# A change to a kernel

A Trainium2 kernel in raw Bass. Each change is traced through the code before it is run; then its result is given, and at the end why.

## The inputs

From the reference program:

~~~python
kernel_name = 'mk_xattn_ffn_d1_seqx_r8_2a81ad'
~~~

The reference program's inputs, by name, type and shape:

~~~text
x: float32 [128, 64, 128]
ctx_1024: float32 [128, 64, 128]
L0_xattn_Wq: float32 [128, 128]
L0_xattn_bq: float32 [128]
L0_xattn_Wk: float32 [128, 128]
L0_xattn_bk: float32 [128]
L0_xattn_Wv: float32 [128, 128]
L0_xattn_bv: float32 [128]
L0_ffn_W_router: float32 [8, 128]
L0_ffn_b_router: float32 [8]
L0_ffn_experts_inter: float32 [8, 128, 512]
L0_ffn_experts_out: float32 [8, 512, 128]
~~~

## The kernel

This version passes the check below. Parts that the changes do not touch are left out, as marked.

~~~python
import concourse.bass as bass
from concourse import mybir
from contextlib import ExitStack
F32 = mybir.dt.float32
F32R = mybir.dt.float32r
BF16 = mybir.dt.bfloat16
I32 = mybir.dt.int32
U32 = mybir.dt.uint32
ALU = mybir.AluOpType
ACT = mybir.ActivationFunctionType
AX = mybir.AxisListType
P = 128
BATCHES, SEQ, D = 128, 64, 128
HEADS, HD = 16, 8
EXPERTS, INNER, TOP_K = 8, 512, 2
TOKENS = BATCHES * SEQ
CAPACITY = -(-TOKENS * 5 // (EXPERTS * 4))
TILES = TOKENS // P
G = 4
CHUNKS = TILES // G
TOK = G * P
SLOTS = EXPERTS * CAPACITY
SLOT_TILES = CAPACITY // P
ROW_GATE, ROW_TOKEN, ROW = D, D + EXPERTS, D + EXPERTS + 8
NO_SLOT = 16384
LN_EPS, L2_EPS = 1e-5, 1e-12
RING = 4
ROWS_RING = 8
PLACES_RING = 4
IT = INNER // P
UNITS = [(0, 1), (1, 1)] + [(c, 2) for c in range(2, CHUNKS, 2)]
LAST = len(UNITS) - 1
DUO = 2 * G
PAIR = 2
GROUPS = SLOT_TILES // PAIR
ALL_GROUPS = EXPERTS * GROUPS
PG = PAIR * P
STEPS = range(-1, CHUNKS + 3)
def valid(chunk):
    return 0 <= chunk < CHUNKS
def after(engine, sem, number):
    if number >= 0:
        engine.wait_ge(sem, number + 1)
def unit_of(chunk):
    return chunk if chunk < 2 else chunk // 2 + 1
def scatters(u):
    return UNITS[u][1] * G * TOP_K
def may_be_full(u):
    return UNITS[u][0] * TOK * TOP_K >= SLOTS
def first_half(s):
    return next((u for u, (first, number) in enumerate(UNITS) if first + number + 1 == s), None)
def second_half(s):
    return first_half(s - 1)
def tiles(u):
    first, number = UNITS[u]
    return slice(first % 2 * G, first % 2 * G + number * G)
class Local:
    def __init__(self, engine, sem):
        self.engine, self.sem, self.count, self.named = engine, sem, 0, {}
    def add(self, instruction, name=None):
        instruction.then_inc(self.sem, 1)
        self.count += 1
        self.named[name] = self.count
    def wait(self, name=None):
        self.engine.wait_ge(self.sem, self.named[name] if name else self.count)
def build(nc, x, ctx_t, wq_t, bq, wkv_t, bkv, wr_t, br, w_in, w_out, out, slots):
    with ExitStack() as stack:
        def sb(name, shape, dt=F32):
            return stack.enter_context(nc.sbuf_tensor(name, shape, dt))
        def sem(name):
            return stack.enter_context(nc.semaphore(name))
# ... lines 72 to 86 left out
        before = sb("before", [P, P], BF16)
        ones = sb("ones", [P, P], BF16)
        iota8 = sb("iota8", [P, EXPERTS])
        slot_no = sb("slot_no", [P, SLOT_TILES])
        token_no = sb("token_no", [P, TILES], I32)
        zeros = sb("zeros", [P, D])
        x_sb = sb("x_sb", [P, RING, G, D])
        ct_sb = sb("ct_sb", [P, RING, TOK])
        rows = sb("rows", [P, ROWS_RING, G, ROW])
        xn = sb("xn", [P, 2, G, D])
        xnt = sb("xnt", [P, TOK])
        qt = sb("qt", [P, 2, TOK])
        kvb = sb("kvb", [P, 2, G, 2, D])
        sq = sb("sq", [P, G, 2, D])
# ... lines 101 to 103 left out
        state = sb("state", [P, 2, G, D])
        x1t = sb("x1t", [P, TOK])
        sums = sb("sums", [P, 2, 2, G, 6])
        mean_var = sb("mean_var", [P, 2, 2, G, 2])
        std = sb("std", [P, 2, G])
        inv = sb("inv", [P, ROWS_RING, 2, G])
        shift = sb("shift", [P, 2, G])
        scaled = sb("scaled", [P, DUO, EXPERTS])
# ... lines 112 to 123 left out
        earlier = sb("earlier", [P, 2, EXPERTS], BF16)
# ... lines 125 to 127 left out
        place_f = sb("place_f", [P, DUO, TOP_K])
        fewest = sb("fewest", [1, LAST + 1], I32)
        place_no = sb("place_no", [P, PLACES_RING, DUO * TOP_K], I32)
        wi_sb = sb("wi_sb", [P, 2, INNER])
        wo_sb = sb("wo_sb", [P, 2, IT * D])
        wi_hi = sb("wi_hi", [P, 2, INNER], F32R)
        wi_lo = sb("wi_lo", [P, 2, INNER], F32R)
        wo_hi = sb("wo_hi", [P, 2, IT * D], F32R)
        wo_lo = sb("wo_lo", [P, 2, IT * D], F32R)
        xg = sb("xg", [P, 2, SLOT_TILES, ROW])
        gate = sb("gate", [P, 2, SLOT_TILES])
        filled = sb("filled", [P, EXPERTS, SLOT_TILES], U32)
        token = sb("token", [P, EXPERTS, SLOT_TILES], I32)
        xgt_hi = sb("xgt_hi", [P, 2, PG], F32R)
        xgt_lo = sb("xgt_lo", [P, 2, PG], F32R)
        hid_hi = sb("hid_hi", [P, 2, IT * PG], F32R)
        hid_lo = sb("hid_lo", [P, 2, IT * PG], F32R)
        yt = sb("yt", [P, 2, PG])
        y_sb = sb("y_sb", [P, 2, SLOT_TILES, D])
        ps0, ps1, ps2, ps3 = [stack.enter_context(nc.psum_tensor(f"ps{i}", [P, 1024], F32)) for i in range(4)]
        ps_kv = ps0[:, :].rearrange("p (g a d) -> p g a d", g=G, a=2)
# ... lines 149 to 155 left out
        def turned(t):
            e, g = t // GROUPS, t % GROUPS
            u = e * (GROUPS + 1) + g + (g >= 2)
            return ps2[:, 512 * (u % 2):512 * (u % 2) + PG]
        def centred(e):
            return ps0[:, 0:INNER] if e == 0 else ps2[:, 0:INNER]
        small_loaded = sem("small_loaded")
        kv_consts_loaded = sem("kv_consts_loaded")
        bias_loaded = sem("bias_loaded")
        consts_made = sem("consts_made")
        x_loaded = [sem(f"x_loaded{b}") for b in range(RING)]
        ct_loaded = [sem(f"ct_loaded{b}") for b in range(RING)]
        rows_sent = [sem(f"rows_sent{u}") for u in range(LAST + 1)]
        x1_stored = [sem(f"x1_stored{b}") for b in range(ROWS_RING)]
        dummies_stored = sem("dummies_stored")
        x_normed, x_turned, xnt_made = map(sem, ("x_normed", "x_turned", "xnt_made"))
        kv_projected, q_projected, qt_made = map(sem, ("kv_projected", "q_projected", "qt_made"))
        kv_copied, kv_squared, kv_rooted, norms_ready, kn_made = map(
            sem, ("kv_copied", "kv_squared", "kv_rooted", "norms_ready", "kn_made"))
        bias_ready, wr_turned, wr_ready = map(sem, ("bias_ready", "wr_turned", "wr_ready"))
        state_summed, state_made, attended, x1_made = map(
            sem, ("state_summed", "state_made", "attended", "x1_made"))
        x1_turned, x1t_made, logits_ready = map(sem, ("x1_turned", "x1t_made", "logits_ready"))
        var_ready, std_ready, scales_ready = map(sem, ("var_ready", "std_ready", "scales_ready"))
        shift_ready, exp_ready, routed_ready, earlier_ready, rank_ready, rank_taken, place_ready = map(
            sem, ("shift_ready", "exp_ready", "routed_ready", "earlier_ready", "rank_ready", "rank_taken", "place_ready"))
        last_summed, last_counted, all_summed, slots_ready = map(
            sem, ("last_summed", "last_counted", "all_summed", "slots_ready"))
        pads_cleared = sem("pads_cleared")
        dve_order = sem("dve_order")
        pool_order = sem("pool_order")
        weights_loaded = [sem(f"weights_loaded{b}") for b in range(2)]
        xg_begun = [sem(f"xg_begun{b}") for b in range(2)]
        xg_loaded = [sem(f"xg_loaded{b}") for b in range(2)]
        wi_centred, weights_high, weights_low = map(sem, ("wi_centred", "weights_high", "weights_low"))
        gates_made = sem("gates_made")
        rows_added = [sem(f"rows_added{b}") for b in range(2)]
        group_turned, xgt_high, xgt_low, up_done, hid_high, hid_low = map(
            sem, ("group_turned", "xgt_high", "xgt_low", "up_done", "hid_high", "hid_low"))
        yt_made, y_turned, down_done, y_made = map(sem, ("yt_made", "y_turned", "down_done", "y_made"))
        x_c = x.rearrange("(c g p) d -> c p g d", g=G, p=P)
        out_c = out[0:TOKENS, :].rearrange("(c g p) d -> c p g d", g=G, p=P)
        slots_e = slots.rearrange("(e j p) r -> e p j r", e=EXPERTS, p=P)
        def norms_of(s):
            return slice(0 if valid(s + 1) else 1, 2 if valid(s - 2) else 1)
        block = stack.enter_context(nc.Block())
        @block.sync
        def _(sp):
            def load(c):
                if not valid(c):
                    return
                if c >= RING:
                    after(sp, x1_made, c - RING)
                    after(sp, kv_projected, c - RING)
                sp.dma_start(ct_sb[:, c % RING, :], ctx_t[:, c * TOK:(c + 1) * TOK]).then_inc(ct_loaded[c % RING], 16)
                sp.dma_start(x_sb[:, c % RING], x_c[c]).then_inc(x_loaded[c % RING], 16)
            def store(c):
                if not valid(c):
                    return
                after(sp, x1_made, c)
                sp.dma_start(out_c[c], rows[:, c % ROWS_RING, :, 0:D]).then_inc(x1_stored[c % ROWS_RING], 16)
            def load_weights(e):
                par = e % 2
                sp.dma_start(wi_sb[:, par, :], w_in[e]).then_inc(weights_loaded[par], 16)
                sp.dma_start(wo_sb[:, par, :].rearrange("p (t h) -> p t h", t=IT),
                             w_out[e].rearrange("(t p) h -> p t h", p=P)).then_inc(weights_loaded[par], 16)
            def load_slots(e):
                par = e % 2
                sp.dma_start(xg[:, par, 0:PAIR, :], slots_e[e][:, 0:PAIR, :]).then_inc(xg_begun[par], 16)
                sp.dma_start(xg[:, par, PAIR:SLOT_TILES, :], slots_e[e][:, PAIR:SLOT_TILES, :]) \
                    .then_inc(xg_loaded[par], 16)
            sp.dma_start(wkv_sb[:, :], wkv_t).then_inc(kv_consts_loaded, 16)
            sp.dma_start(ct_sb[:, 0, :], ctx_t[:, 0:TOK]).then_inc(ct_loaded[0], 16)
            sp.dma_start(bkv_sb[:, :], bkv.rearrange("(a d) -> a d", a=1).broadcast_to([P, 2 * D])) \
                .then_inc(bias_loaded, 16)
            sp.dma_start(br_sb[:, :], br.rearrange("(a d) -> a d", a=1).broadcast_to([P, EXPERTS])) \
                .then_inc(small_loaded, 16)
            for s in STEPS:
                load(s + 2)
                store(s - 1)
                if s == 2:
                    sp.wait_ge(pads_cleared, 1)
                    sp.dma_start(out[TOKENS:TOKENS + P, :], zeros[:, :]).then_inc(dummies_stored, 16)
                    for e in range(2):
                        load_weights(e)
            sp.wait_ge(slots_ready, 1)
            load_slots(0)
            sp.wait_ge(xg_loaded[0], 16)
            load_slots(1)
            for e in range(2, EXPERTS):
                sp.wait_ge(weights_low, 2 * (e - 2) + 2)
                load_weights(e)
                after(sp, group_turned, (e - 2) * GROUPS + GROUPS - 1)
                after(sp, gates_made, e - 2)
                load_slots(e)
        @block.gpsimd
        def _(pool):
            order = Local(pool, pool_order)
            order.add(pool.memset(ident[:, :], 0.0))
            order.add(pool.memset(centre[:, :], -1.0 / D))
            order.add(pool.memset(head_mask[:, :], 1.0))
            order.add(pool.memset(before[:, :], 1.0))
            pool.memset(ones[:, :], 1.0)
            pool.memset(eps_sb[:, :], LN_EPS)
            order.wait()
            order.add(pool.affine_select(out=ident[:, :], in_=ident[:, :], compare_op=ALU.not_equal, fill=1.0,
                                         base=0, pattern=[[-1, P]], channel_multiplier=1))
            pool.affine_select(out=centre[:, :], in_=centre[:, :], compare_op=ALU.not_equal, fill=1.0 - 1.0 / D,
                               base=0, pattern=[[-1, P]], channel_multiplier=1)
            order.add(pool.affine_select(out=head_mask[:, :], in_=head_mask[:, :], compare_op=ALU.is_ge, fill=0.0,
                                         base=0, pattern=[[-HD, HEADS], [0, HD]], channel_multiplier=1))
            order.wait()
            pool.affine_select(out=head_mask[:, :], in_=head_mask[:, :], compare_op=ALU.is_ge, fill=0.0,
                               base=HD - 1, pattern=[[HD, HEADS], [0, HD]], channel_multiplier=-1)
            pool.affine_select(out=before[:, :], in_=before[:, :], compare_op=ALU.is_gt, fill=0.0,
                               base=0, pattern=[[1, P]], channel_multiplier=-1)
            pool.drain().then_inc(consts_made, 2)
            pool.iota(iota8[:, :], pattern=[[1, EXPERTS]], base=0, channel_multiplier=0,
                      allow_small_or_imprecise_dtypes=True)
            pool.iota(slot_no[:, :], pattern=[[P, SLOT_TILES]], base=0, channel_multiplier=1,
                      allow_small_or_imprecise_dtypes=True)
            pool.iota(token_no[:, :], pattern=[[P, TILES]], base=0, channel_multiplier=1)
            pool.iota(token[:, :, :], pattern=[[0, EXPERTS], [0, SLOT_TILES]], base=TOKENS, channel_multiplier=1)
            pool.memset(zeros[:, :], 0.0)
            pool.memset(rows[:, :, :, ROW_TOKEN + 1:ROW], 0.0)
            pool.drain().then_inc(pads_cleared, 1)
            def keep_pace(u, pair):
                c = sum(UNITS[u]) + 1
                if pair == 1 and valid(c):
                    after(pool, x1_made, c)
                if pair == 2 and valid(c + 2):
                    after(pool, q_projected, c + 2)
                if pair == 3 and valid(c + 3):
                    after(pool, kv_projected, c + 3)
                if pair == 4 and valid(c + 1):
                    after(pool, attended, c + 1)
                if pair == 5 and valid(c + 2):
                    after(pool, state_summed, c + 2)
                if pair == 6:
                    if valid(c + 3):
                        after(pool, q_projected, c + 3)
                    elif valid(c + 1):
                        after(pool, x1_made, c + 1)
                if pair == 7:
                    if valid(c + 4):
                        after(pool, kv_projected, c + 4)
                    elif valid(c + 2):
                        after(pool, x1_made, c + 2)
            def scatter(u):
                first, number = UNITS[u]
                for j in range(scatters(u)):
                    c = first + j // (G * TOP_K)
                    if j % 2 == 0:
                        keep_pace(u, j // 2)
                    pool.indirect_dma_start(
                        slots[:, :], bass.IndirectOffsetOnAxis(ap=place_no[:, u % PLACES_RING, j:j + 1], axis=0),
                        rows[:, c % ROWS_RING, j // TOP_K % G, :], None, bounds_check=SLOTS - 1, oob_is_err=False,
                    ).then_inc(rows_sent[u], 16)
            for u in range(LAST + 1):
                if not may_be_full(u):
                    after(pool, place_ready, u)
                    scatter(u)
                elif u < LAST:
                    after(pool, place_ready, u)
                    least = pool.value_load(fewest[0:1, u:u + 1])
                    with pool.If(least < CAPACITY):
                        scatter(u)
                        pool.wait_ge(rows_sent[u], 16 * scatters(u))
                else:
                    for w in range(LAST + 1):
                        if not may_be_full(w):
                            pool.wait_ge(rows_sent[w], 16 * scatters(w))
                    pool.wait_ge(last_counted, 1)
                    least = pool.value_load(fewest[0:1, u:u + 1])
                    with pool.If(least < CAPACITY):
                        after(pool, place_ready, u)
                        scatter(u)
                        pool.wait_ge(rows_sent[u], 16 * scatters(u))
                        pool.sem_inc(slots_ready, 1)
                    with pool.Else():
                        pool.sem_inc(slots_ready, 1)
            for b in range(ROWS_RING):
                pool.wait_ge(x1_stored[b], 16 * (CHUNKS // ROWS_RING))
            pool.wait_ge(dummies_stored, 16)
            for e in range(EXPERTS):
                after(pool, gates_made, e)
                if e > 0:
                    pool.wait_ge(rows_added[(e - 1) % 2], 16 * SLOT_TILES * ((e - 1) // 2 + 1))
                for j in range(SLOT_TILES):
                    if j % PAIR == 0:
                        after(pool, y_made, e * GROUPS + j // PAIR)
                    pool.indirect_dma_start(
                        out[:, :], bass.IndirectOffsetOnAxis(ap=token[:, e, j:j + 1], axis=0),
                        y_sb[:, e % 2, j, :], None, compute_op=ALU.add,
                    ).then_inc(rows_added[e % 2], 16)
            for b in range(2):
                pool.wait_ge(rows_added[b], 16 * SLOT_TILES * (EXPERTS // 2))
        @block.scalar
        def _(act):
            act.dma_start(x_sb[:, 0], x_c[0]).then_inc(x_loaded[0], 16)
            act.dma_start(wq_sb[:, :], wq_t).then_inc(small_loaded, 16)
            act.dma_start(bq_sb[:, :], bq.rearrange("(p a) -> p a", a=1)).then_inc(small_loaded, 16)
            act.dma_start(wr_sb[:, :], wr_t).then_inc(small_loaded, 16)
            act.wait_ge(consts_made, 2)
            act.activation(unused[:, :], eps_sb[:, :], ACT.Sqrt)
            def roots(s):
                if valid(s + 1) or valid(s - 2):
                    after(act, var_ready, s + 1)
                    after(act, scales_ready, s)
                    act.activation(std[:, norms_of(s), :], mean_var[:, s % 2, norms_of(s), :, 1], ACT.Sqrt,
                                   bias=eps_sb[:, :]).then_inc(std_ready, 1)
            def norm1(n):
                after(act, scales_ready, n)
                after(act, x_turned, n - 2)
                for g in range(G):
                    ins = act.activation(xn[:, n % 2, g, :], x_sb[:, n % RING, g, :], ACT.Identity,
                                         scale=inv[:, (n - 1) % ROWS_RING, 0, g:g + 1], bias=shift[:, (n - 1) % 2, g:g + 1])
                ins.then_inc(x_normed, 1)
            def high_part(e, which):
                par = e % 2
                if which == 0:
                    after(act, wi_centred, e)
                    act.copy(wi_hi[:, par, :], centred(e)).then_inc(weights_high, 1)
                else:
                    act.wait_ge(weights_loaded[par], 32 * (e // 2 + 1))
                    act.copy(wo_hi[:, par, :], wo_sb[:, par, :]).then_inc(weights_high, 1)
            for s in STEPS:
                n, l = s + 1, s - 2
                u = first_half(s)
# ... lines 385 to 407 left out
                if valid(n):
                    norm1(n)
                if s == CHUNKS:
                    for which in range(2):
                        high_part(0, which)
                if u is not None:
                    after(act, shift_ready, u)
                    act.activation(expo[:, tiles(u), :], shifted[:, tiles(u), :], ACT.Exp).then_inc(exp_ready, 1)
                    if s + 1 < CHUNKS + 2:
                        act.activation(unused[:, :], eps_sb[:, :], ACT.Sqrt)
            for i in range(-1, ALL_GROUPS + 2):
# ... lines 419 to 431 left out
                if 0 <= y:
                    e = y // GROUPS
                    if y % GROUPS == 0:
                        after(act, gates_made, e)
                        if e >= 2:
                            act.wait_ge(rows_added[e % 2], 16 * SLOT_TILES * (e // 2))
                    after(act, y_turned, y)
                    for q in range(PAIR):
# ... lines 440 to 447 left out
        def _(dve):
            order = Local(dve, dve_order)
            order.add(dve.memset(earlier[:, 0, :], 0.0))
            def spread(scalars, t):
                return scalars.broadcast_to([P, t.stop - t.start, EXPERTS])
            def stats(n):
                dve.wait_ge(x_loaded[n % RING], 16 * (n // RING + 1))
                for g in range(G):
                    ins = dve.bn_stats(sums[:, (n - 1) % 2, 0, g, :], x_sb[:, n % RING, g, :])
                order.add(ins, "sums 1")
            def means(s):
                order.wait("sums 1" if valid(s + 1) else "sums 2")
                for ln in range(2)[norms_of(s)]:
                    for g in range(G):
                        ins = dve.bn_aggr(mean_var[:, s % 2, ln, g, :], sums[:, s % 2, ln, g, :])
                ins.then_inc(var_ready, 1)
            def invert(s):
                after(dve, std_ready, s + 1)
                order.add(dve.reciprocal(inv[:, s % ROWS_RING, norms_of(s), :], std[:, norms_of(s), :]), "inverse")
            def shift_means(s):
                order.wait("inverse")
                if valid(s + 1):
                    dve.scalar_tensor_tensor(shift[:, s % 2, :], mean_var[:, s % 2, 0, :, 0], -1.0,
                                             inv[:, s % ROWS_RING, 0, :], ALU.mult, ALU.mult).then_inc(scales_ready, 1)
                else:
                    dve.sem_inc(scales_ready, 1)
            def sum_squares(s):
                after(dve, kv_squared, s)
                order.add(dve.tensor_reduce(ss[:, :, :, :], sq[:, :, :, :].rearrange("p g a (h i) -> p g a h i", i=HD),
                                            AX.X, ALU.add), "squares")
            def guard_norms(s):
                order.wait("squares")
                dve.tensor_scalar(ss[:, :, :, :], ss[:, :, :, :], L2_EPS * L2_EPS, None, ALU.max).then_inc(norms_ready, 1)
            def mask_state(a):
                after(dve, state_summed, a)
                after(dve, attended, a - 1)
                dve.tensor_tensor(state[:, :, :, :].rearrange("p h g d -> p (h g) d"),
                                  ps_state.rearrange("p h g d -> p (h g) d"),
                                  head_mask[:, None, :].broadcast_to([P, 2 * G, D]),
                                  ALU.mult).then_inc(state_made, 1)
            def norm_products(s):
                after(dve, kv_rooted, s)
                order.add(dve.tensor_tensor(key_scale[:, :, :], kv_norm[:, :, 0, :], kv_norm[:, :, 1, :], ALU.mult), "norms")
            def invert_norms(s):
                order.wait("norms")
                order.add(dve.reciprocal(key_scale[:, :, :], key_scale[:, :, :]), "key scale")
            def scale_keys(s):
                after(dve, kv_copied, s)
                order.wait("key scale")
                keys = kvb[:, s % 2, :, 0, :].rearrange("p g (h i) -> p g h i", i=HD)
                dve.tensor_tensor(keys, keys, key_scale[:, :, :, None].broadcast_to([P, G, HEADS, HD]),
                                  ALU.mult).then_inc(kn_made, 1)
            def residual(a):
                after(dve, attended, a)
                if a >= ROWS_RING:
                    dve.wait_ge(x1_stored[a % ROWS_RING], 16)
                    w = unit_of(a - ROWS_RING)
                    dve.wait_ge(rows_sent[w], 16 * scatters(w))
                dve.tensor_tensor(rows[:, a % ROWS_RING, :, 0:D], x_sb[:, a % RING], ps_o, ALU.add).then_inc(x1_made, 1)
            def stats2(a):
                after(dve, x1_made, a)
                for g in range(G):
                    ins = dve.bn_stats(sums[:, a % 2, 1, g, :], rows[:, a % ROWS_RING, g, 0:D])
                order.add(ins, "sums 2")
            def inverse2(u):
                first, number = UNITS[u]
                k = (first + 2) % ROWS_RING
                return inv[:, k:k + number, 1, :]
            def by_chunk(tile):
                return tile.rearrange("p (k g) e -> p k g e", g=G)
            def experts_of(u):
                t = tiles(u)
# ... lines 520 to 531 left out
            def choices_of(u):
                t = tiles(u)
                number = t.stop - t.start
                order.wait("best numbers")
                order.add(dve.tensor_tensor(
                    chosen[:, t, :, :], best_no[:, t, 0:TOP_K, None].broadcast_to([P, number, TOP_K, EXPERTS]),
                    iota8[:, None, None, :].broadcast_to([P, number, TOP_K, EXPERTS]), ALU.is_equal), "chosen")
                order.add(dve.tensor_scalar(first_slot[:, t, :], best_no[:, t, 0:TOP_K], float(CAPACITY), float(NO_SLOT),
                                            ALU.mult, ALU.add), "first slots")
                order.wait("chosen")
                order.add(dve.tensor_tensor(either[:, t, :], chosen[:, t, 0, :], chosen[:, t, 1, :], ALU.add), "either")
            def step(s):
                n, a, l = s + 1, s - 1, s - 2
                p1, p2 = first_half(s), second_half(s)
                if p2 is not None:
                    first, number = UNITS[p2]
                    t, k, columns = tiles(p2), first % ROWS_RING, number * G * TOP_K
                if valid(n):
                    stats(n)
                if p2 is not None:
                    after(dve, exp_ready, p2)
                    order.wait("either")
# ... lines 554 to 556 left out
                if valid(n) or valid(l):
                    means(s)
                if p2 is not None:
                    after(dve, routed_ready, p2)
                    order.add(dve.tensor_reduce(in_chunk[:, :], routed[:, t, :].rearrange("p g e -> p e g"),
                                                AX.X, ALU.add), "in chunk")
                if valid(s):
                    sum_squares(s)
                if p2 is not None:
                    order.wait("in chunk")
                    dve.tensor_tensor(earlier[:, 1 - p2 % 2, :], earlier[:, p2 % 2, :], in_chunk[:, :],
# ... lines 568 to 570 left out
                elif valid(n) or valid(l):
                    invert(s)
                if s == CHUNKS + 1:
                    dve.wait_ge(last_summed, 1)
                    dve.tensor_reduce(fewest[0:1, LAST:LAST + 1], ps_last[0:1, :], AX.X, ALU.min).then_inc(last_counted, 1)
                if valid(s):
                    guard_norms(s)
                if p2 is not None:
                    after(dve, rank_ready, p2)
                    order.add(dve.scalar_tensor_tensor(fits[:, t, :], ps_rank[:, t, :], float(CAPACITY), routed[:, t, :],
                                                       ALU.is_lt, ALU.mult), "fits")
                    if may_be_full(p2) and p2 < LAST:
                        dve.tensor_reduce(fewest[0:1, p2:p2 + 1], ps_rank[0:1, t.start, :], AX.X, ALU.min)
                    if valid(n) or valid(l):
# ... lines 585 to 588 left out
                if valid(n) or valid(l):
                    shift_means(s)
                if p2 is not None:
                    order.wait("inverse total")
                    order.add(dve.tensor_tensor(coef[:, 0:number, :], total[:, t].rearrange("p (k g) -> p k g", g=G),
# ... lines 594 to 603 left out
                if p2 is not None:
# ... lines 605 to 607 left out
                    order.wait("places by choice")
                    order.add(dve.tensor_reduce(place_f[:, t, :], place_k[:, t, :, :], AX.X, ALU.add), "slots")
                if valid(s):
                    invert_norms(s)
                if p2 is not None:
                    dve.tensor_copy(rows[:, k:k + number, :, ROW_TOKEN].rearrange("p k g -> p (k g)").bitcast(I32),
                                    token_no[:, first * G:(first + number) * G])
                    order.wait("slots")
                    if p2 >= PLACES_RING:
                        dve.wait_ge(rows_sent[p2 - PLACES_RING], 16 * scatters(p2 - PLACES_RING))
                    dve.tensor_tensor(place_no[:, p2 % PLACES_RING, 0:columns],
                                      place_f[:, t, :].rearrange("p g k -> p (g k)"),
                                      first_slot[:, t, :].rearrange("p g k -> p (g k)"), ALU.add).then_inc(place_ready, 1)
                if valid(s):
                    scale_keys(s)
                if p1 is not None:
                    first, number = UNITS[p1]
                    after(dve, logits_ready, first + number - 1)
                    order.add(dve.tensor_tensor(by_chunk(scaled[:, tiles(p1), :]), by_chunk(ps_logit[:, tiles(p1), :]),
                                                inverse2(p1)[:, :, :, None].broadcast_to([P, number, G, EXPERTS]),
                                                ALU.mult), "scaled")
                if valid(a):
                    residual(a)
                if p1 is not None:
                    experts_of(p1)
                if valid(a):
                    stats2(a)
                if p1 is not None:
                    choices_of(p1)
            def split_biases():
# ... lines 638 to 654 left out
            def low_part(e, which):
                par = e % 2
                after(dve, weights_high, 2 * e + which)
                if which == 0:
                    dve.tensor_tensor(wi_lo[:, par, :], centred(e), wi_hi[:, par, :].bitcast(F32),
                                      ALU.subtract).then_inc(weights_low, 1)
                else:
                    dve.tensor_tensor(wo_lo[:, par, :], wo_sb[:, par, :], wo_hi[:, par, :].bitcast(F32),
                                      ALU.subtract).then_inc(weights_low, 1)
            for s in STEPS:
# ... lines 665 to 671 left out
                if s == -1:
                    split_biases()
                if s == CHUNKS:
                    for which in range(2):
                        low_part(0, which)
            dve.wait_ge(all_summed, 1)
            order.add(dve.tensor_tensor(filled[:, :, :], slot_no[:, None, :].broadcast_to([P, EXPERTS, SLOT_TILES]),
                                        ps_count[:, :, None].broadcast_to([P, EXPERTS, SLOT_TILES]), ALU.is_lt), "filled")
            for i in range(-1, ALL_GROUPS):
                t = i + 1
                if t < ALL_GROUPS:
                    e, par = t // GROUPS, t // GROUPS % 2
                    after(dve, xgt_high, t)
                    dve.tensor_tensor(xgt_lo[:, t % 2, :], turned(t),
                                      xgt_hi[:, t % 2, :].bitcast(F32), ALU.subtract).then_inc(xgt_low, 1)
                    if t % GROUPS == 1:
                        dve.wait_ge(xg_loaded[par], 16 * (e // 2 + 1))
                        if e >= 2:
                            after(dve, y_made, (e - 2) * GROUPS + GROUPS - 1)
                        dve.tensor_copy(gate[:, par, :], xg[:, par, :, ROW_GATE + e])
                        if e == 0:
                            order.wait("filled")
                        dve.copy_predicated(token[:, e, :], filled[:, e, :],
                                            xg[:, par, :, ROW_TOKEN].bitcast(I32)).then_inc(gates_made, 1)
                if 0 <= i:
                    after(dve, hid_high, i)
# ... lines 698 to 704 left out
        def _(pe):
            pe.wait_ge(consts_made, 2)
            def centre_wi(e):
                pe.wait_ge(weights_loaded[e % 2], 32 * (e // 2 + 1))
                pe.matmul(centred(e), centre[:, :], wi_sb[:, e % 2, :], start=True, stop=True).then_inc(wi_centred, 1)
            for s in STEPS:
                n, a, l = s + 1, s - 1, s - 2
                u = second_half(s)
                if valid(a):
                    after(pe, kn_made, a)
                    after(pe, state_made, a - 1)
                    for g in range(G):
                        for h in range(2):
                            half = slice(SEQ * h, SEQ * (h + 1))
                            ins = pe.matmul(ps_state[:, h, g, :], kvb[half, a % 2, g, 0, :], kvb[half, a % 2, g, 1, :],
                                            start=True, stop=True)
                    ins.then_inc(state_summed, 1)
                if u is not None:
                    after(pe, routed_ready, u)
                    t = tiles(u)
# ... lines 725 to 731 left out
                if valid(l):
                    after(pe, x1_made, l)
                    after(pe, xnt_made, min(s, CHUNKS - 1))
                    after(pe, x1t_made, l - 1)
                    for g in range(G):
                        ins = pe.transpose(ps_t[:, P * g:P * (g + 1)], rows[:, l % ROWS_RING, g, 0:D], ident[:, :])
                    ins.then_inc(x1_turned, 1)
                if s == 0:
# ... lines 740 to 757 left out
                if valid(l):
                    if l == 0:
                        pe.wait_ge(wr_ready, 1)
                    after(pe, x1t_made, l)
                    if u is not None:
                        after(pe, rank_taken, u)
                    if s == CHUNKS + 1:
                        pe.wait_ge(last_counted, 1)
                    for g in range(G):
# ... lines 767 to 769 left out
                if valid(a):
                    after(pe, qt_made, a)
                    after(pe, state_made, a)
                    after(pe, x1_made, a - 1)
                    for g in range(G):
                        for h in range(2):
                            tokens = slice(P * g + SEQ * h, P * g + SEQ * (h + 1))
                            ins = pe.matmul(ps_o[SEQ * h:SEQ * (h + 1), g, :], qt[:, a % 2, tokens], state[:, h, g, :],
                                            start=True, stop=True)
                    ins.then_inc(attended, 1)
                if s == CHUNKS:
                    after(pe, kv_copied, CHUNKS - 1)
                    centre_wi(0)
                    after(pe, rank_taken, u)
                    after(pe, earlier_ready, u)
                    pe.matmul(ps_last, ones[:, :], earlier[:, 1 - u % 2, :], start=True, stop=True).then_inc(last_summed, 1)
                if valid(n):
# ... lines 787 to 793 left out
                    ins.then_inc(x_turned, 1)
            after(pe, rank_taken, LAST)
            after(pe, earlier_ready, LAST)
            pe.matmul(ps_count, ones[:, :], earlier[:, 1 - LAST % 2, :], start=True, stop=True).then_inc(all_summed, 1)
            for i in range(-1, ALL_GROUPS + 2):
                t, m, y = i + 1, i - 1, i - 2
# ... lines 800 to 811 left out
                if 0 <= i < ALL_GROUPS:
                    e, par = i // GROUPS, i // GROUPS % 2
                    if i % GROUPS == 0:
                        after(pe, weights_low, 2 * e + 1)
                    after(pe, xgt_low, i)
                    after(pe, hid_low, i - 2)
                    for k in range(IT):
                        bank = [ps0, ps1][i % 2][:, PG * k:PG * (k + 1)]
                        w_hi, w_lo = (w[:, par, P * k:P * (k + 1)] for w in (wi_hi, wi_lo))
                        pe.matmul(bank, w_hi, xgt_hi[:, i % 2, :], start=True, stop=False)
                        pe.matmul(bank, w_hi, xgt_lo[:, i % 2, :], start=False, stop=False)
                        ins = pe.matmul(bank, w_lo, xgt_hi[:, i % 2, :], start=False, stop=True)
                    ins.then_inc(up_done, 1)
                    if i % GROUPS == 0 and e + 1 < EXPERTS:
                        centre_wi(e + 1)
                if 0 <= y:
                    after(pe, yt_made, y)
                    after(pe, y_made, y - 2)
                    for q in range(PAIR):
                        ins = pe.transpose(ps3[:, 512 * (y % 2) + PG + P * q:512 * (y % 2) + PG + P * (q + 1)],
                                           yt[:, y % 2, P * q:P * (q + 1)], ident[:, :])
                    ins.then_inc(y_turned, 1)
                if 0 <= m < ALL_GROUPS:
                    par = m // GROUPS % 2
                    after(pe, hid_low, m)
                    after(pe, y_made, m - 2)
                    bank = ps3[:, 512 * (m % 2):512 * (m % 2) + PG]
                    for k in range(IT):
                        h_hi, h_lo = (h[:, m % 2, PG * k:PG * (k + 1)] for h in (hid_hi, hid_lo))
                        w_hi, w_lo = (w[:, par, D * k:D * (k + 1)] for w in (wo_hi, wo_lo))
                        pe.matmul(bank, w_hi, h_hi, start=(k == 0), stop=False)
                        pe.matmul(bank, w_hi, h_lo, start=False, stop=False)
                        ins = pe.matmul(bank, w_lo, h_hi, start=False, stop=(k == IT - 1))
                    ins.then_inc(down_done, 1)
def kernel(x, ctx_1024, L0_xattn_Wq, L0_xattn_bq, L0_xattn_Wk, L0_xattn_bk, L0_xattn_Wv, L0_xattn_bv,
           L0_ffn_W_router, L0_ffn_b_router, L0_ffn_experts_inter, L0_ffn_experts_out):
    import numpy as np
    import concourse.bacc as bacc
    from concourse.bass_utils import run_bass_kernel_spmd
    nc = bacc.Bacc("TRN2", target_bir_lowering=False, num_devices=1)
    arrays = {
        "x": np.asarray(x).reshape(TOKENS, D),
        "ctx_t": np.asarray(ctx_1024).reshape(TOKENS, D).T,
        "wq_t": np.asarray(L0_xattn_Wq).T,
        "bq": np.asarray(L0_xattn_bq),
        "wkv_t": np.concatenate([np.asarray(L0_xattn_Wk).T, np.asarray(L0_xattn_Wv).T], axis=1),
        "bkv": np.concatenate([np.asarray(L0_xattn_bk), np.asarray(L0_xattn_bv)]),
        "wr_t": np.asarray(L0_ffn_W_router).T,
        "br": np.asarray(L0_ffn_b_router),
        "w_in": np.asarray(L0_ffn_experts_inter),
        "w_out": np.asarray(L0_ffn_experts_out),
    }
    arrays = {name: np.ascontiguousarray(a) for name, a in arrays.items()}
    drams = [nc.dram_tensor(name + "_dram", a.shape, F32, kind="ExternalInput").ap() for name, a in arrays.items()]
    out = nc.dram_tensor("out_dram", (TOKENS + P, D), F32, kind="ExternalOutput").ap()
    slots = nc.dram_tensor("slots_dram", (SLOTS, ROW), F32).ap()
    build(nc, *drams, out, slots)
    r = run_bass_kernel_spmd(nc, [{name + "_dram": a for name, a in arrays.items()}], core_ids=[0])
    return r.results[0]["out_dram"][0:TOKENS].reshape(BATCHES, SEQ, D)
~~~

## The check

Each version is built for the chip and then run in the instruction-level simulator with its race detector on. The run must end, and the outputs must be finite and agree with the reference within bounds. A version can fail by a data race, a semaphore race, a deadlock, NaN or inf, wrong values, a read of memory that it has not written, or a refusal by the build. The simulator fills memory that was never written with NaN and refuses most reads of bytes that still belong to an earlier tile.

## Change 1, to the kernel above

~~~diff
--- before.py
+++ after.py
@@ -193,9 +193,10 @@
         group_turned, xgt_high, xgt_low, up_done, hid_high, hid_low = map(
             sem, ("group_turned", "xgt_high", "xgt_low", "up_done", "hid_high", "hid_low"))
         yt_made, y_turned, down_done, y_made = map(sem, ("yt_made", "y_turned", "down_done", "y_made"))
-        x_c = x.rearrange("(c g p) d -> c p g d", g=G, p=P)
-        out_c = out[0:TOKENS, :].rearrange("(c g p) d -> c p g d", g=G, p=P)
-        slots_e = slots.rearrange("(e j p) r -> e p j r", e=EXPERTS, p=P)
+        x_c = x.rearrange("(c p g) d -> c p g d", g=G, p=P)
+        out_c = out[0:TOKENS, :].rearrange("(c p g) r -> c p g r", g=G, p=P)
+        slots_e = slots.rearrange("(e p j) r -> e p j r", e=EXPERTS, p=P)
+        out_parts = out.rearrange("n (q w) -> (n q) w", w=16)
         def norms_of(s):
             return slice(0 if valid(s + 1) else 1, 2 if valid(s - 2) else 1)
         block = stack.enter_context(nc.Block())
@@ -209,16 +210,18 @@
                     after(sp, kv_projected, c - RING)
                 sp.dma_start(ct_sb[:, c % RING, :], ctx_t[:, c * TOK:(c + 1) * TOK]).then_inc(ct_loaded[c % RING], 16)
                 sp.dma_start(x_sb[:, c % RING], x_c[c]).then_inc(x_loaded[c % RING], 16)
-            def store(c):
-                if not valid(c):
+            def store(u):
+                if u is None:
                     return
-                after(sp, x1_made, c)
-                sp.dma_start(out_c[c], rows[:, c % ROWS_RING, :, 0:D]).then_inc(x1_stored[c % ROWS_RING], 16)
+                after(sp, place_ready, u)
+                first, number = UNITS[u]
+                for c in range(first, first + number):
+                    sp.dma_start(out_c[c], rows[:, c % ROWS_RING, :, :]).then_inc(x1_stored[c % ROWS_RING], 16)
             def load_weights(e):
                 par = e % 2
                 sp.dma_start(wi_sb[:, par, :], w_in[e]).then_inc(weights_loaded[par], 16)
                 sp.dma_start(wo_sb[:, par, :].rearrange("p (t h) -> p t h", t=IT),
-                             w_out[e].rearrange("(t p) h -> p t h", p=P)).then_inc(weights_loaded[par], 16)
+                             w_out[e].rearrange("p (t h) -> p t h", t=IT)).then_inc(weights_loaded[par], 16)
             def load_slots(e):
                 par = e % 2
                 sp.dma_start(xg[:, par, 0:PAIR, :], slots_e[e][:, 0:PAIR, :]).then_inc(xg_begun[par], 16)
@@ -232,12 +235,13 @@
                 .then_inc(small_loaded, 16)
             for s in STEPS:
                 load(s + 2)
-                store(s - 1)
+                store(second_half(s - 1))
                 if s == 2:
                     sp.wait_ge(pads_cleared, 1)
-                    sp.dma_start(out[TOKENS:TOKENS + P, :], zeros[:, :]).then_inc(dummies_stored, 16)
+                    sp.dma_start(out[TOKENS:TOKENS + P, 0:D], zeros[:, :]).then_inc(dummies_stored, 16)
                     for e in range(2):
                         load_weights(e)
+            store(LAST)
             sp.wait_ge(slots_ready, 1)
             load_slots(0)
             sp.wait_ge(xg_loaded[0], 16)
@@ -272,9 +276,9 @@
             pool.drain().then_inc(consts_made, 2)
             pool.iota(iota8[:, :], pattern=[[1, EXPERTS]], base=0, channel_multiplier=0,
                       allow_small_or_imprecise_dtypes=True)
-            pool.iota(slot_no[:, :], pattern=[[P, SLOT_TILES]], base=0, channel_multiplier=1,
+            pool.iota(slot_no[:, :], pattern=[[1, SLOT_TILES]], base=0, channel_multiplier=SLOT_TILES,
                       allow_small_or_imprecise_dtypes=True)
-            pool.iota(token_no[:, :], pattern=[[P, TILES]], base=0, channel_multiplier=1)
+            pool.iota(token_no[:, :], pattern=[[TOK, CHUNKS], [1, G]], base=0, channel_multiplier=G)
             pool.iota(token[:, :, :], pattern=[[0, EXPERTS], [0, SLOT_TILES]], base=TOKENS, channel_multiplier=1)
             pool.memset(zeros[:, :], 0.0)
             pool.memset(rows[:, :, :, ROW_TOKEN + 1:ROW], 0.0)
@@ -345,7 +349,7 @@
                     if j % PAIR == 0:
                         after(pool, y_made, e * GROUPS + j // PAIR)
                     pool.indirect_dma_start(
-                        out[:, :], bass.IndirectOffsetOnAxis(ap=token[:, e, j:j + 1], axis=0),
+                        out_parts, bass.IndirectOffsetOnAxis(ap=token[:, e, j:j + 1], axis=0),
                         y_sb[:, e % 2, j, :], None, compute_op=ALU.add,
                     ).then_inc(rows_added[e % 2], 16)
             for b in range(2):
@@ -850,7 +854,7 @@
     from concourse.bass_utils import run_bass_kernel_spmd
     nc = bacc.Bacc("TRN2", target_bir_lowering=False, num_devices=1)
     arrays = {
-        "x": np.asarray(x).reshape(TOKENS, D),
+        "x": np.asarray(x).reshape(CHUNKS, G, P, D).transpose(0, 2, 1, 3).reshape(TOKENS, D),
         "ctx_t": np.asarray(ctx_1024).reshape(TOKENS, D).T,
         "wq_t": np.asarray(L0_xattn_Wq).T,
         "bq": np.asarray(L0_xattn_bq),
@@ -859,12 +863,13 @@
         "wr_t": np.asarray(L0_ffn_W_router).T,
         "br": np.asarray(L0_ffn_b_router),
         "w_in": np.asarray(L0_ffn_experts_inter),
-        "w_out": np.asarray(L0_ffn_experts_out),
+        "w_out": np.asarray(L0_ffn_experts_out).reshape(EXPERTS, IT, P, D).transpose(0, 2, 1, 3).reshape(EXPERTS, P, IT * D),
     }
     arrays = {name: np.ascontiguousarray(a) for name, a in arrays.items()}
     drams = [nc.dram_tensor(name + "_dram", a.shape, F32, kind="ExternalInput").ap() for name, a in arrays.items()]
-    out = nc.dram_tensor("out_dram", (TOKENS + P, D), F32, kind="ExternalOutput").ap()
+    out = nc.dram_tensor("out_dram", (TOKENS + P, ROW), F32, kind="ExternalOutput").ap()
     slots = nc.dram_tensor("slots_dram", (SLOTS, ROW), F32).ap()
     build(nc, *drams, out, slots)
     r = run_bass_kernel_spmd(nc, [{name + "_dram": a for name, a in arrays.items()}], core_ids=[0])
-    return r.results[0]["out_dram"][0:TOKENS].reshape(BATCHES, SEQ, D)
+    result = r.results[0]["out_dram"][0:TOKENS, 0:D]
+    return result.reshape(CHUNKS, P, G, D).transpose(0, 2, 1, 3).reshape(BATCHES, SEQ, D)
~~~

### Trace

1. Hunks in order.
   - `x_c`, `out_c`: DRAM row c*512 + 4p + g now sits at partition p, group g. `out_c` rows become 144 wide.
   - `slots_e`: slot 10p + j of an expert at partition p, tile j.
   - `out_parts`: new view of `out`, rows of 16 elements.
   - `store`: now per unit, waits on `place_ready`, and sends whole 144-element rows, incrementing `x1_stored`.
   - `load_weights`: `w_out[e]` viewed as "p (t h)".
   - `STEPS` loop: `store(second_half(s - 1))`, a dummy store to columns `0:D`, and a final `store(LAST)`.
   - `slot_no` and `token_no`: new iotas. The `token` iota stays as it was.
   - Final scatter: destination `out_parts` instead of `out[:, :]`.
   - Host: `x` and `w_out` permuted, `out` widened to ROW, result cut to D columns and permuted back.

2. The x layout. The host puts token c*512 + g*128 + p at DRAM row c*512 + 4p + g. `x_c` loads that row into `x_sb[p, c%4, g]`. The tile therefore holds the same tokens as before, and the context columns, which are untouched, still match. The host's result permutation is the exact inverse. This place is consistent.

3. The w_out layout. The host array becomes (8, 128, 512), and position [e, p, t*128 + h] holds the old [e, t*128 + p, h]. `w_out[e].rearrange("p (t h) -> p t h", t=IT)` gives shape [128, 4, 128], matching the destination view of `wo_sb`. Same values, longer contiguous runs.

4. The slot layout. Position [e, p, j] of `slots_e` is slot e*1280 + 10p + j. `slot_no` is j + 10p: partition 0 gives 0..9, partition 1 gives 10..19, partition 127 gives 1270..1279. `filled` compares exactly this number with the count, so the predicate follows the load. `place_no` addresses `slots` by plain slot number and is independent of the view. Closed by `channel_multiplier=SLOT_TILES`.

5. The moved store: can it deadlock? UNITS is (0,1), (1,1), (2,2), ..., (14,2), so LAST is 8. Unit 0: `first_half` at s = 2, `second_half` at s = 3, so SP stores it at its own s = 4, after `load(6)`. Unit 2 (chunks 2, 3): halves at 5 and 6, stored at s = 7 after `load(9)`. The last unit has halves at 17 and 18, would be stored at s = 19, which is outside STEPS (-1..18), and `store(LAST)` supplies it once. The vector step s needs chunk s+1 loaded, which SP issues at its step s-1, behind stores whose `place_ready` was made at vector step s-3 or earlier. `residual(8)` at vector step 9 needs chunk 0 stored, which was issued at SP step 4. `residual(10)` at vector step 11 needs chunk 2, issued at SP step 7. No cycle appears. Each `x1_stored[b]` gets 2 increments of 16, meeting the pool's wait for 16 * (16 // 8) = 32.

6. The wider source of the store. Columns 0..127 come from `residual`. The token column comes from the `tensor_copy` issued before the `place_no` instruction, whose increment the store awaits; the scatter of `rows` awaits the same number. The gate write lies in left-out lines, so its place is not claimed, though the pool scatter reads those same bytes after the same `place_ready`. Pads come from the pool's memset, and SP passes `sp.wait_ge(pads_cleared, 1)` at s = 2, before its first store at s = 4. Reuse: `residual(a)` for a >= 8 waits for the store of chunk a-8 and for its scatters.

7. `token_no`: what numbers are in it? The pattern [[512, 16], [1, 4]] with multiplier 4 gives c*512 + g + 4p for column 4c + g. Partition 0 of chunk 0: 0, 1, 2, 3; partition 1: 4..7; partition 127 of chunk 15: 8188..8191. These are row numbers of `out` in the new order, in units of whole 144-element rows. They go unscaled into `rows[..., ROW_TOKEN]`, through `slots` into `xg`, and by `copy_predicated` into `token`. Unfilled entries keep 8192 + p.

8. `out_parts`: what does an index mean there? ROW = 128 + 8 + 8 = 144, and 144 / 16 = 9, so the view has (8192 + 128) * 9 = 74880 rows of 16 elements. The view's row for token n begins at 9n, but `ap=token[:, e, j:j + 1], axis=0` supplies n.
   - n = 0: element 0, correct.
   - n = 1: element 16, inside row 0 of `out`; the right place is element 144.
   - n = 100: element 1600, which is row 11, column 16; the right row is 100.
   - n = 8191: element 131056, which is row 910, column 16.

   Does any printed line multiply by 9? The `token_no` pattern, the `token` base (`base=TOKENS`) and the copies between them do not. The left-out lines are unchanged by the diff, and the printed path from `token_no` to `token` is complete. The expert outputs are therefore added at the wrong places for every token but 0.

9. Consequence in values. The highest index 8319 begins at element 133104 and spans 128 elements, ending below 134000. The buffer has 8320 * 144 elements, so nothing leaves it. Rows up to about 930 are touched, all stored in full before (the pool waits on every `x1_stored`), so nothing unwritten is read. Token rows beyond that keep only the residual x1 without any expert contribution, and the first 930 or so receive sums of other tokens' outputs. The numbers stay finite; token bit patterns in column 136 are tiny as fp32.

10. Is there also an overlap? Tokens less than 8 apart now share bytes: n covers elements 16n to 16n + 127. Slots 10p + j and 10p + j + 1 hold nearby tokens and lie in tiles j and j + 1, whose scatters have no wait between them. The Trainium skill's DMA page says an accumulate reads its destination and writes it later, so overlapping accumulates in flight can lose additions, and repeated destinations inside one DMA do too. Whether the detector resolves indirect addresses finely enough to report this is unknown; the earlier code also kept several scatters of one expert in flight to `out`.

11. Legality of the operand: the source row is 128 elements against a view row of 16. The Trainium skill does not say how the builder treats that width, so a refusal cannot be drawn from the printed lines. If it takes the run length from the source, step 9 holds; if it wrote only 16 elements, the values would be wrong as well.

12. Weighing. The layouts of x, weights, slots and the delayed store all hold together. The scatter's index is in the wrong unit by a factor of 9, which is certain on every schedule and gives finite wrong output. An overlap report or a width refusal is possible but rests on unseen behaviour. The forecast is a failure by wrong values.

Verdict before the run: it gives wrong values (chance of passing: 4 in 100).

### Result

The version failed with a data race.

~~~text
RaceCondition: Single-core race (core 0)
READ(out_dram) without proper synchronization with prior op WRITE(out_dram) that updates None to 16, but this READ only waited on None >= 0. Both are SDMA packets (numbered per (queue, engine) ring, over the whole run, in the order their producers registered them): prior is packet #99 on SWDGE queue 0 (qPoolDynamic) engine 0; current is packet #97 on SWDGE queue 0 (qPoolDynamic) engine 2: different SDMA engines of one queue, and nothing but a waited semaphore orders packets across engines. Remedy: wait the earlier DMA's semaphore before issuing the later one, or keep every packet of one destin [cut]
Prior Instruction I-693 :  PL DMACopy out=[dt.float32@out_dram_set:[[16, 74880], [1, 16]]] in=[dt.float32@y_sb_set:[[2560, 128], [1, 128]], dt.int32@token_set:[[80, 128], [1, 1]], R[Pool_last_index_691]] queue=qPoolDynamic mode=Copy oob_is_err=True cce_op=AluOpType.add single_packet=False ant_dge_precooked=False  update:S[rows_added0]+=16
Current Instruction I-693 :  PL DMACopy out=[dt.float32@out_dram_set:[[16, 74880], [1, 16]]] in=[dt.float32@y_sb_set:[[2560, 128], [1, 128]], dt.int32@token_set:[[80, 128], [1, 1]], R[Pool_last_index_691]] queue=qPoolDynamic mode=Copy oob_is_err=True cce_op=AluOpType.add single_packet=False ant_dge_precooked=False  update:S[rows_added0]+=16
~~~

## Trying a fix

Steps 8 and 10 found it. I-693 writes `out_dram` at `[16, 74880]`, so a token is 16 elements, not 144, apart: packet #99 on engine 0 writes bytes that packet #97 on engine 2 reads. `token_no` and the `token` dummies need the factor `ROW // 16`, 9.

~~~diff
--- before.py
+++ after.py
@@ -279,6 +279,8 @@
             pool.iota(slot_no[:, :], pattern=[[1, SLOT_TILES]], base=0, channel_multiplier=SLOT_TILES,
                       allow_small_or_imprecise_dtypes=True)
-            pool.iota(token_no[:, :], pattern=[[TOK, CHUNKS], [1, G]], base=0, channel_multiplier=G)
-            pool.iota(token[:, :, :], pattern=[[0, EXPERTS], [0, SLOT_TILES]], base=TOKENS, channel_multiplier=1)
+            pool.iota(token_no[:, :], pattern=[[TOK * (ROW // 16), CHUNKS], [ROW // 16, G]], base=0,
+                      channel_multiplier=G * (ROW // 16))
+            pool.iota(token[:, :, :], pattern=[[0, EXPERTS], [0, SLOT_TILES]], base=TOKENS * (ROW // 16),
+                      channel_multiplier=ROW // 16)
             pool.memset(zeros[:, :], 0.0)
             pool.memset(rows[:, :, :, ROW_TOKEN + 1:ROW], 0.0)
~~~

Token n now starts at element 144n, so different tokens' 128-element accumulates are disjoint. The largest index, 74871, ends its run at element 1198064 of 1198080, and stays exact in fp32. The remaining risk is an expert with several empty slots: the new slot layout can place them in one partition, whose dummy row then repeats across tiles in flight. The capacity is below the average expert load, so a pass is likely. Chance of passing: 86 in 100.

The patched version passed the check.

The run confirms that the factor 9 makes the tokens' runs disjoint and the values right; it was not run on a chip. The patch cures the fault, adds no order and gives up no part of the change. The forecast's risk stays: with the slot layout 10p + j, two empty slots of one partition share a dummy row across unwaited scatters. Per-slot dummy rows would mend that, with a larger `out`.

## Why change 1 failed

The rule is that destinations of accumulates in flight together must be disjoint, even inside one scatter, because no semaphore wait can go between its rows and nothing orders them across DMA engines. Before the change an index step into `out[:, :]` was 128 elements, the width of a source row, and one expert takes a token at most once; that kept an expert's tokens apart.

The fault is real on a chip. The Trainium skill's DMA page says another accumulate's write landing between an accumulate's read and write is lost; the misplaced sums are wrong regardless.

The trace in hindsight. Step 8 found the wrong unit, and step 10 the overlap: "Tokens less than 8 apart now share bytes". The ranking failed in step 12, which put wrong values first and said that an overlap report "rests on unseen behaviour". Wrong values are seen only by comparing outputs after the run; the race detector works during it.

Step 10 looked for the overlap mainly between tiles j and j + 1, while the reported one lies inside a single scatter. It also weakened itself with "the earlier code also kept several scatters of one expert in flight to `out`". There the tokens' rows were disjoint, and `pool.wait_ge(rows_added[(e - 1) % 2], ...)` orders one expert after the previous. The unscaled iotas and the `y_sb` width, all printed, showed that the disjointness was gone.

Step 9's bound holds: 8319 * 16 + 128 is 133232, below 134000. Step 11 left the width open; the build accepted it and the scatter ran.

To carry over. When a scatter's destination is re-viewed in smaller rows, check that every index producer is rescaled by the same factor, and whether the written runs now overlap: with accumulates in flight together, those of one DMA included, that is a race, met before any comparison of values.
